# A change to a kernel

A Trainium2 kernel in raw Bass for eight cores. Each change is traced through the code before it is run; then its result is given, and at the end why.

## The inputs

From the reference program:

~~~python
kernel_name = 'mk_flamingo_gated_d2_seqx_r8_7cd373'
~~~

The reference program's inputs, by name, type and shape, before any split over the cores:

~~~text
x: float32 [4, 256, 256]
ctx_512: float32 [4, 256, 64]
g_xattn: float32 [2]
g_ffn: float32 [2]
L0_xattn_q_norm_w: float32 [256]
L0_xattn_k_norm_w: float32 [64]
L0_xattn_w_out: float32 [256, 256]
L0_ffn_w1: float32 [1024, 256]
L0_ffn_b1: float32 [1024]
L0_ffn_w2: float32 [256, 1024]
L0_ffn_b2: float32 [256]
L1_xattn_Wq: float32 [2048, 256]
L1_xattn_w_kc_q: float32 [16, 128, 192]
L1_xattn_w_kc_kv: float32 [16, 128, 64]
L1_xattn_W_qr: float32 [16, 192, 64]
L1_xattn_W_kr: float32 [16, 64, 64]
L1_xattn_Wo: float32 [256, 2048]
L1_ffn_router_w: float32 [64, 256]
L1_ffn_gate_up_proj: float32 [64, 128, 256]
L1_ffn_down_proj: float32 [64, 256, 64]
L1_ffn_shared_gate_w: float32 [64, 256]
L1_ffn_shared_up_w: float32 [64, 256]
L1_ffn_shared_down_w: float32 [256, 64]
L1_ffn_shared_expert_gate_w: float32 [1, 256]
~~~

## The kernel

This version passes the check below. Parts that the changes do not touch are left out, as marked.

~~~python
from contextlib import ExitStack
import numpy as np
import concourse.bass as bass
from concourse import mybir
ALU = mybir.AluOpType
ACT = mybir.ActivationFunctionType
AX = mybir.AxisListType
F32 = mybir.dt.float32
F32R = mybir.dt.float32r
BF16 = mybir.dt.bfloat16
P = 128
CORES = 8
SEQS, T, D = 4, 256, 256
HALVES = T // P
DC = 64
KD = D // P
KT = T // P
EPS = 1e-5
TINY = 1e-5
NEG = -1e30
ROUND = 12582912.0
QH, HD, GROUPS = 16, 16, 4
SETS = QH // GROUPS
STRIP = 2 * HD
HID = 1024
HK = HID // P
HALF = HID // 2
LH, LK, LQ, LR = 16, 128, 192, 64
HP = LH // 2
FCH = 2 * LQ // P
LHALF = LQ // 2
LREST = LHALF - DC
KEYW = 2 * P
FOLDW = (("wqr", KEYW), ("wkr", P), ("wkckv", 2 * DC), ("wo", 2 * D))
QUERYW = (("wq", 2 * D), ("wkcq", 2 * LQ))
E, EI, TOPK = 64, 64, 8
QUAD = 4
QUADS = E // QUAD
QI = QUAD * EI
GW = KD * 2 * QI
QW = GW + 2 * D
RAW_QUADS, OWN_QUADS, FOLD_QUADS = 2, 4, 6
HI_SLOTS = 9
AHEAD = 5
CHUNK = GW // 4
RW = E + 1
SHARED = (("router", KD * RW), ("gate_up", KD * 2 * EI), ("down", D))
PARAMS = (("g", 4), ("qw", D), ("kw", DC), ("b1", HID), ("b2", D))
PARAMS_EARLY = 4 + D + DC
CONSTS = (("cos0", HD), ("sin0", HD), ("cos0k", KT * HD), ("sin0k", KT * HD), ("ident", P), ("causal", T),
          ("cosk", KT * DC), ("sink", KT * DC), ("cosq", FCH * P), ("sinq", FCH * P))
CONSTS_ROPE = 2 * HD + 2 * KT * HD
CONSTS_EARLY = CONSTS_ROPE + P + T
def offsets(table):
    at, out = 0, {}
    for name, w in table:
        out[name] = (at, w)
        at += w
    return out, at
def pair_order(a):
    lo, hi = (a[:, n * LHALF:(n + 1) * LHALF] for n in range(2))
    own = [np.concatenate([lo[j, :DC], hi[j, :DC]]) for j in range(2)]
    return np.stack([*own, np.concatenate([lo[0, DC:], lo[1, DC:], hi[0, DC:], hi[1, DC:]])])
# ... lines 64 to 67 left out
    def put(name, a):
        at, w = tabs[name]
        c[:, at:at + w] = np.asarray(a, f32).reshape(P, w)
    t = np.arange(T, dtype=f32)
    mine = slice(half * P, (half + 1) * P)
    def angles(dim):
        inv = (f32(1.0) / f32(10000.0) ** (np.arange(0, dim, 2, dtype=f32) / f32(dim))).astype(f32)
        return (t[:, None] * inv[None, :]).astype(f32)
    def by_tile(a):
        return a.reshape(KT, P, -1).transpose(1, 0, 2)
    def signed(s):
        h = s.shape[-1] // 2
        return np.concatenate([-s[:, :h], s[:, h:]], -1)
# ... lines 81 to 83 left out
    scale = f32(HD ** -0.5)
# ... lines 85 to 97 left out
LAG = {"heads": 0, "queries": 1, "reduced": 2, "scores": 3, "sums": 3, "scaled": 4, "turned": 5, "values": 6, "output": 7}
C_STEPS = HP + max(LAG.values())
PE_ORDER = ("heads", "turned", "scores", "queries", "output", "values", "reduced")
ACT_ORDER = ("heads", "split", "scores", "values", "reduced")
POOL_ORDER = ("scaled", "queries")
DVE_ORDER = ("turned", "scores", "queries", "sums")
SPLIT_STEPS = range(1, 2 * AHEAD + 1)
SPLIT_AT = {q - 1: q for q in range(AHEAD, QUADS)}
FOLD_KINDS = ("keys", "output")
FOLDS = HP * len(FOLD_KINDS)
FOLDED = {"set 1": 1, "set 2": 2, "set 3": 4, "set 4": 5, "norm": 9, "h1": 12, "turned": 13, "y": 16}
POINTS = list(FOLDED)
FOLD_BANK = (7, 7, 7, 3, 4, 7, 5, 3, 4, 7, 6, 3, 1, 0, 6, 3)
FOLD_BY_DVE = (7, 8, 9, 10, 13, 15)
WARM = {"start": 24, "scores": 4, "attn": 3, "norm": 1, "gelu": 4, "y": 1, "router": 10}
def folds_before(point):
    n = POINTS.index(point)
    return FOLDED[POINTS[n - 1]] if n else 0
def folds_by(dve, end):
    return sum((n in FOLD_BY_DVE) == dve for n in range(end))
def last_fold_in(bank, end=FOLDS):
    return max((n for n in range(end) if FOLD_BANK[n] == bank), default=None)
def at_step(i, stage):
    p = i - LAG[stage]
    return (p,) if 0 <= p < HP else ()
def in_order(stages, i):
    return [(stage, p) for stage in stages for p in at_step(i, stage)]
class OwnSteps:
    def __init__(self, eng, sem):
        self.eng, self.sem, self.n = eng, sem, 0
    def __call__(self, ins):
        self.n += 1
        ins.then_inc(self.sem, 1)
        self.eng.wait_ge(self.sem, self.n)
def flamingo_core(nc, x, ctx, consts, params, wout, w1, w2, fold_w, query_w, shared, experts, out):
    tabs, CONSTW = offsets(CONSTS)
# ... lines 134 to 137 left out
    with ExitStack() as stack:
        def sb(name, shape, dt=F32):
            return stack.enter_context(nc.sbuf_tensor(name, shape, dt))
        def sem(name):
            return stack.enter_context(nc.semaphore(name))
        pair_bank = [stack.enter_context(nc.psum_tensor(f"pair_bank{i}", [P, 2, 512], F32)) for i in range(4)]
        bank = [pair_bank[i // 2][:, i % 2, :] for i in range(8)]
        with ExitStack() as room:
            def rsb(name, shape, dt=F32):
                return room.enter_context(nc.sbuf_tensor(name, shape, dt))
# ... lines 148 to 154 left out
        own_low = sb("own_low", [P, OWN_QUADS * QW], F32R)
        qk_high, mout_high = sb("qk_high", [P, 3 * GW], F32R), sb("mout_high", [P, HP * D], F32R)
        x_sb, ctx_sb = sb("x_sb", [P, D]), sb("ctx_sb", [P, KT, DC])
        c_sb, par = sb("c_sb", [P, CONSTW]), sb("par", [P, PARW])
        tg = sb("tg", [P, 4])
        stats, mv = sb("stats", [P, 6]), sb("mv", [P, 2])
        var_eps, rstd = sb("var_eps", [P, 1]), sb("rstd", [P, 1])
        xn = sb("xn", [P, D])
        filler = sb("filler", [P, 2 * T], BF16)
        ones = sb("ones", [P, P])
        table_warm = sb("table_warm", [P, 8])
        def const(name):
            at, w = tabs[name]
            return c_sb[:, at:at + w]
        def param(name):
            at, w = pars[name]
            return par[:, at:at + w]
        ident = const("ident")
# ... lines 173 to 189 left out
        def lat(p, name):
            room, table, width = (fold_raw, fws, FW) if name in fws else (query_raw, qws, QRW)
            at, w = table[name]
            return room[:, p * width + at:p * width + at + w]
        quad_rooms = ((own_quads[:], own_low[:], OWN_QUADS), (w_raw[:].rearrange("p n w -> p (n w)"), w_low[:], RAW_QUADS),
                      (fold_raw[:], fold_low[:], FOLD_QUADS), (query_raw[:], query_low[:], QUADS))
        def quad_place(q, part):
            for *room, count in quad_rooms:
                if q < count:
                    return room[part][:, q * QW:(q + 1) * QW]
                q -= count
        def quad(q):
            return quad_place(q, 0)
        def quad_lo(q):
            return quad_place(q, 1)
        def sha(name):
            at, w = shas[name]
            return sh_sb[:, at:at + w]
        with ExitStack() as room:
            def rsb(name, shape, dt=F32):
                return room.enter_context(nc.sbuf_tensor(name, shape, dt))
# ... lines 211 to 230 left out
            hT = rsb("hT", [P, KD, P])
# ... lines 232 to 237 left out
            rmax, tsum, tinv, sgate = (rsb(n, [P, 1]) for n in ("rmax", "tsum", "tinv", "sgate"))
            rexp, chosen, comb = rsb("rexp", [P, E]), rsb("chosen", [P, E]), rsb("comb", [P, E])
# ... lines 240 to 249 left out
        def quad_hi(q):
            return hi_slots[q % HI_SLOTS]
        def split_chunks(q):
            return 4 * min(q + 1, AHEAD)
        def split_low(eng, q, lo, hi):
            return eng.tensor_tensor(quad_lo(q)[:, lo:hi], quad(q)[:, lo:hi], quad_hi(q).bitcast(F32)[:, lo:hi],
                                     ALU.subtract)
        def across(a, n):
            return a.unsqueeze(1).broadcast_to([P, n, a.shape[-1]])
# ... lines 259 to 263 left out
        dve_own, pool_own, act_own = sem("dve_own"), sem("pool_own"), sem("act_own")
# ... lines 265 to 283 left out
        c_var, c_root, xc_ready, hT_ready, hT_sb = (sem(n) for n in ("c_var", "c_root", "xc_ready", "hT_ready", "hT_sb"))
        heads_ready, heads_sb, lq_ready, lq_turned, roped, last_roped, qr_ready, q_pair_sb = (
            sem(n) for n in ("heads_ready", "heads_sb", "lq_ready", "lq_turned", "roped", "last_roped", "qr_ready", "q_pair_sb"))
        ls_ready, lneg_ready, lexp_done, linv_ready, lscaled, lpT_ready, lpT_sb, lpv_done = (
            sem(n) for n in ("ls_ready", "lneg_ready", "lexp_done", "linv_ready", "lscaled", "lpT_ready", "lpT_sb", "lpv_done"))
        ctxT_sb, lout_done = sem("ctxT_sb"), sem("lout_done")
        d_var, d_root, xd_ready, hTd_ready, hTd_sb = (sem(n) for n in ("d_var", "d_root", "xd_ready", "hTd_ready", "hTd_sb"))
        logits_ready, rmax_ready, rexp_done, sgate_done = (
            sem(n) for n in ("logits_ready", "rmax_ready", "rexp_done", "sgate_done"))
        gate_ready, silu_done, act_ready, actT_ready, actT_sb, down_done, x4_done = (
            sem(n) for n in ("gate_ready", "silu_done", "act_ready", "actT_ready", "actT_sb", "down_done", "x4_done"))
        e_hi_ready, e_lo_pool, e_lo_dve, hT_hi_ready, hT_lo_ready = (
            sem(n) for n in ("e_hi_ready", "e_lo_pool", "e_lo_dve", "hT_hi_ready", "hT_lo_ready"))
        block = stack.enter_context(nc.Block())
        @block.sync
        def _(sp):
            sp.dma_start(x_sb[:], x).then_inc(x_in, 16)
            sp.dma_start(c_sb[:, 0:CONSTS_ROPE], consts[:, 0:CONSTS_ROPE]).then_inc(rope_in, 16)
            sp.dma_start(c_sb[:, CONSTS_ROPE:CONSTS_EARLY], consts[:, CONSTS_ROPE:CONSTS_EARLY]).then_inc(c_in, 16)
# ... lines 303 to 321 left out
            sp.wait_ge(x4_done, 1)
            sp.dma_start(out, x_sb[:]).then_inc(stored, 16)
            sp.wait_ge(stored, 16)
        @block.gpsimd
        def _(g):
            own = OwnSteps(g, pool_own)
            nc.gpsimd.memset(filler[:], 1.0).then_inc(ones_ready, 1)
            nc.gpsimd.memset(ones[:], 1.0).then_inc(ones_ready, 1)
            nc.gpsimd.memset(k_strips[:], 0.0).then_inc(strips_zero, 1)
            nc.gpsimd.memset(q_strips[:], 0.0).then_inc(strips_zero, 1)
            hw = HD // 2
            kw = param("kw").unsqueeze(1).broadcast_to([P, KT, DC])
            c0k = const("cos0k").rearrange("p (i d) -> p i d", d=HD)
            s0k = const("sin0k").rearrange("p (i d) -> p i d", d=HD)
            by_group = lambda a: a.unsqueeze(2).broadcast_to([P, KT, GROUPS, a.shape[-1]])
# ... lines 337 to 348 left out
            g.wait_ge(strips_zero, 1)
            nc.gpsimd.tensor_tensor(k_strips[:, :, :, 0:HD], grouped(kr), grouped(ktmp), ALU.add).then_inc(kr_ready, 1)
            own(nc.gpsimd.memset(v_strips[:], 0.0))
            own(nc.gpsimd.memset(one_strips[:], 0.0))
            for n in range(2):
                nc.gpsimd.tensor_copy(v_strips[:, :, n, :, n * HD:(n + 1) * HD], ctx_sb[:].rearrange("p i (g d) -> p i g d", d=HD)
                                      ).then_inc(v_ready, 1)
                nc.gpsimd.memset(one_strips[:, n, n * HD:(n + 1) * HD], 1.0).then_inc(v_ready, 1)
            nc.gpsimd.memset(unround[:], -ROUND).then_inc(unround_ready, 1)
            g.wait_ge(w_scale_ready, 1)
            for n in range(KD):
                cols = w_raw[:, 0, n * HID:(n + 1) * HID]
                nc.gpsimd.tensor_scalar(cols, cols, w_scale[:, 0:1], ROUND, ALU.mult, ALU.add).then_inc(w_rounded, 1)
            g.wait_ge(par2_in, 16)
            g.wait_ge(tg_ready, 1)
            own(nc.gpsimd.tensor_tensor(b2_gain[:], param("b2"), tg[:, 2:3].broadcast_to([P, D]), ALU.mult))
            g.wait_ge(w_scale_ready, 2)
            nc.gpsimd.tensor_scalar(w_raw[:, 1], w_raw[:, 1], w_scale[:, 1:2], ROUND, ALU.mult, ALU.add).then_inc(w_rounded, 1)
            g.wait_ge(x1_done, 1)
            nc.gpsimd.tensor_tensor(x_biased[:], x_sb[:], b2_gain[:], ALU.add).then_inc(x_biased_ready, 1)
            g.wait_ge(c2_in, 16)
            half = DC // 2
            cosk = const("cosk").rearrange("p (i d) -> p i d", d=DC)
            sink = const("sink").rearrange("p (i d) -> p i d", d=DC)
            for lo, other in ((0, half), (half, 0)):
                nc.gpsimd.tensor_tensor(kvtmp[:, :, lo:lo + half], ctx_sb[:, :, other:other + half],
                                        sink[:, :, lo:lo + half], ALU.mult)
            own(nc.gpsimd.tensor_tensor(kv_r[:, :, 0:DC], ctx_sb[:], cosk, ALU.mult))
            own(nc.gpsimd.tensor_tensor(kv_r[:, :, 0:DC], kv_r[:, :, 0:DC], kvtmp[:], ALU.add))
            nc.gpsimd.tensor_copy(kv_r[:, :, DC:2 * DC], kv_r[:, :, 0:DC]).then_inc(kv_ready, 1)
            def low_of_half(n):
                g.wait_ge(e_hi_ready, n + 1)
                for c in range(2 * (n % 2), 2 * (n % 2) + 2):
                    split_low(nc.gpsimd, n // 2, c * CHUNK, (c + 1) * CHUNK).then_inc(e_lo_pool, 1)
            def add_turned(p):
                if p < HP - 1:
                    g.wait_ge(lq_turned, p + 1)
                    nc.gpsimd.tensor_tensor(own_cos[p % 2][:], own_cos[p % 2][:], partner_sin[p % 2][:], ALU.add
                                            ).then_inc(roped, 1)
            def scale_probs(p):
                g.wait_ge(linv_ready, p + 1)
                for j in range(2):
                    h = 2 * p + j
                    last = nc.gpsimd.tensor_scalar(probs[p % 4][:, j], probs[p % 4][:, j], linv[:, h:h + 1], 0.0,
                                                   ALU.mult, ALU.add)
                last.then_inc(lscaled, 1)
            stages_pool = {"queries": add_turned, "scaled": scale_probs}
            for i in range(C_STEPS):
                for stage, p in in_order(POOL_ORDER, i):
                    stages_pool[stage](p)
                if 2 <= i < 2 + 2 * AHEAD:
                    low_of_half(i - 2)
        def root(act, var_ready, root_ready):
            act.wait_ge(var_ready, 1)
            nc.scalar.activation(rstd[:], var_eps[:], ACT.Sqrt).then_inc(root_ready, 1)
        warmed = []
        def warm(func):
            n = len(warmed)
            warmed.append(func)
            nc.scalar.activation(table_warm[:, n:n + 1], ones[:, 0:1], func)
        def evacuated(s):
            return s // 2 + 1
        def nums_place(c):
            return bank[6][:, 0:P]
        def sums_place(c):
            return bank[6][:, P:2 * P] if c == 0 else bank[0][:, 0:P]
        def fold_home(n):
            p, kind = n // len(FOLD_KINDS), FOLD_KINDS[n % len(FOLD_KINDS)]
            home = {"keys": qk, "output": mout}[kind][:, p]
            return home, bank[FOLD_BANK[n]][:, 0:home.shape[-1]]
        def folds_at(point, dve):
            return [n for n in range(folds_before(point), FOLDED[point]) if (n in FOLD_BY_DVE) == dve]
        @block.scalar
        def _(act):
# ... lines 423 to 427 left out
            act.wait_ge(k_var, 1)
            nc.scalar.activation(rk[:, 1:], rkr[:, 1:], ACT.Sqrt).then_inc(k_root, 1)
            act.wait_ge(a_var, 1)
            nc.scalar.activation(rk[:, 0:1], rkr[:, 0:1], ACT.Sqrt).then_inc(a_root, 1)
            act.wait_ge(par_in, 16)
            nc.scalar.activation(tg[:], param("g"), ACT.Tanh).then_inc(tg_ready, 1)
            def copy_folds(point):
                for n in folds_at(point, False):
                    act.wait_ge(folded, n + 1)
                    home, src = fold_home(n)
                    nc.scalar.copy(home, src).then_inc(fold_act, 1)
            act.wait_ge(kT_ready, 1)
            nc.scalar.copy(keysT[:], bank[4][:, 0:T]).then_inc(keysT_sb, 1)
            act.wait_ge(qT_ready, 2)
            nc.scalar.copy(qT[:, 2:4].rearrange("p s t -> p (s t)"), bank[6][:, 0:2 * P]).then_inc(qT_sb_act, 1)
            def exps(s):
                if s >= 2:
                    act.wait_ge(pT_ready, 2 * (s - 1))
                for g in range(GROUPS):
                    at = GROUPS * s + g
                    act.wait_ge(negmax_ready, at + 1)
                    nc.scalar.activation(set_probs[s % 2][:, g], masked[s % 2][:, g], ACT.Exp, bias=negmax[:, at:at + 1],
                                         scale=-1.0).then_inc(exp_done, 1)
            def evacuate_pT(s):
                act.wait_ge(pT_ready, 2 * s + 2)
                if s >= 2:
                    act.wait_ge(pv_done, s - 1)
                nc.scalar.copy(set_probsT[s % 2][:, 2:4].rearrange("p g k t -> p (g k t)"), bank[5]).then_inc(pT_sb_act, 1)
            def absolutes(n):
                act.wait_ge(w1_in, 16)
                spare = qk[:, HP // 2:].rearrange("p h c -> p (h c)")[:, 0:HID]
                if n > 0:
                    act.wait_ge(w_abs_act, n)
                nc.scalar.activation(spare, w_raw[:, 0, n * HID:(n + 1) * HID], ACT.Abs, accum_out=w_abs[:, n:n + 1]
                                     ).then_inc(w_abs_act, 1)
# ... lines 463 to 471 left out
            def signs(n, rounded, lo, hi):
                act.wait_ge(w_rounded, rounded)
                return nc.scalar.activation(ternary[:, n * KD * HID + lo:n * KD * HID + hi], w_raw[:, n, lo:hi], ACT.Sign,
                                            bias=unround[:])
# ... lines 476 to 489 left out
            act.wait_ge(hT_turned, 2)
            nc.scalar.activation(hqT[:, 1], bank[5], ACT.Copy, bias=-ROUND).then_inc(hqT_act, 1)
            warm(ACT.Sqrt)
            copy_folds("h1")
            copy_folds("turned")
            act.wait_ge(kvT_ready, 1)
            nc.scalar.copy(keys_c[:], bank[5][:, 0:T]).then_inc(keys_c_sb, 1)
            root(act, c_var, c_root)
            copy_folds("y")
            warm(ACT.Exp)
            def exps_c(p):
                act.wait_ge(lneg_ready, p + 1)
                if p >= 4:
                    act.wait_ge(lpT_ready, p - 3)
                for j in range(2):
                    h = 2 * p + j
                    last = nc.scalar.activation(probs[p % 4][:, j], bank[j][:, 0:T], ACT.Exp, bias=lneg[:, h:h + 1],
                                                accum_out=lsum[:, h:h + 1])
                last.then_inc(lexp_done, 1)
            def evacuate_heads(p):
                act.wait_ge(heads_ready, p + 1)
                if p >= 2:
                    act.wait_ge(lq_ready, p - 1)
                nc.scalar.copy(q_heads[p % 2][:].rearrange("p j t -> p (j t)"), bank[7][:, 0:2 * P]).then_inc(heads_sb, 1)
            def evacuate_q(p):
                act.wait_ge(qr_ready, p + 1)
                if p >= 2:
                    act.wait_ge(ls_ready, p - 1)
                nc.scalar.copy(q_pair[p % 2][:], bank[6][:, 0:P]).then_inc(q_pair_sb, 1)
            def evacuate_ctx(p):
                act.wait_ge(lpv_done, p + 1)
                if p >= 2:
                    act.wait_ge(lout_done, p - 1)
                nc.scalar.copy(ctxT[p % 2][:], bank[5][:, 0:P]).then_inc(ctxT_sb, 1)
            def split_high(q, half):
                act.wait_ge(e_in[q], 16)
                if 5 <= q < 7:
                    act.wait_ge(qr_ready, HP)
                if 7 <= q < HI_SLOTS:
                    act.wait_ge(lout_done, HP)
                if q >= HI_SLOTS:
                    act.wait_ge(gate_ready, q - HI_SLOTS + 2)
                cols = slice(half * GW // 2, (half + 1) * GW // 2)
                nc.scalar.copy(quad_hi(q)[:, cols], quad(q)[:, cols]).then_inc(e_hi_ready, 1)
            stages_act = {"heads": evacuate_heads, "scores": exps_c, "values": evacuate_ctx, "reduced": evacuate_q}
            for i in range(C_STEPS):
                for stage in ACT_ORDER:
                    if stage == "split":
                        for n, step_of_half in enumerate(SPLIT_STEPS):
                            if step_of_half == i:
                                split_high(*divmod(n, 2))
                    else:
                        for p in at_step(i, stage):
                            stages_act[stage](p)
            warm(ACT.Sqrt)
            root(act, d_var, d_root)
            warm(ACT.Exp)
            act.wait_ge(hTd_sb, 1)
            nc.scalar.copy(hT_hi[:].rearrange("p k t -> p (k t)"), hT[:].rearrange("p k t -> p (k t)")).then_inc(hT_hi_ready, 1)
            act.wait_ge(rmax_ready, 1)
            nc.scalar.activation(rexp[:], bank[6][:, 0:E], ACT.Exp, bias=rmax[:, 0:1]).then_inc(rexp_done, 1)
            nc.scalar.activation(sgate[:], bank[6][:, E:RW], ACT.Exp, scale=-1.0).then_inc(sgate_done, 1)
            warm(ACT.Silu)
            def gates(n):
                act.wait_ge(gate_ready, n + 1)
                if n >= 2:
                    act.wait_ge(act_ready, n - 1)
                w = EI if n == 0 else QI
                nc.scalar.activation(silu[n % 2][:, 0:w], bank[n % 3][:, 0:w], ACT.Silu).then_inc(silu_done, 1)
            def evacuate_act(n):
                act.wait_ge(actT_ready, n + 1)
                src = bank[4 + n % 2]
                if n == 0:
                    nc.scalar.copy(actT_shared[:], src[0:EI, 0:P]).then_inc(actT_sb, 1)
                else:
                    if n >= 3:
                        act.wait_ge(down_done, n - 1)
                    nc.scalar.copy(actT[n % 2][:].rearrange("p c t -> p (c t)"), src[:, 0:2 * P]).then_inc(actT_sb, 1)
            for n in range(QUADS + 1):
                if n >= 2:
                    evacuate_act(n - 2)
                if n in SPLIT_AT:
                    split_high(SPLIT_AT[n], 0)
                gates(n)
                if n in SPLIT_AT:
                    split_high(SPLIT_AT[n], 1)
            for n in range(QUADS - 1, QUADS + 1):
                evacuate_act(n)
        @block.tensor
        def _(pe):
            def fold_keys(p, dst):
                for f in range(KEYW // P):
                    last = nc.tensor.matmul(dst[:, f * P:(f + 1) * P], lat(p, "wqr")[:, f * P:(f + 1) * P],
                                            lat(p, "wkr"), start=True, stop=True)
                return last
            def fold_output(p, dst):
                wkckv = lat(p, "wkckv").rearrange("p (j d) -> p j d", j=2)
                wo = lat(p, "wo").rearrange("p (j d) -> p j d", j=2)
                for j in range(2):
                    last = nc.tensor.matmul(dst[j * DC:(j + 1) * DC], wkckv[:, j], wo[:, j], start=True, stop=True)
                return last
            def copied_out(b, end=FOLDS):
                n = last_fold_in(b, end)
                if n is not None:
                    copy_done(n)
            def copy_done(n):
                by_dve = n in FOLD_BY_DVE
                pe.wait_ge(fold_dve if by_dve else fold_act, folds_by(by_dve, n + 1))
# ... lines 598 to 612 left out
            def keep_clock(count, free_bank):
                for _ in range(count):
                    nc.tensor.matmul(free_bank, filler[:, 0:P], filler[:], start=True, stop=True)
# ... lines 616 to 629 left out
            def scores(s):
                if s == 0:
                    pe.wait_ge(keysT_sb, 1)
                    pe.wait_ge(qT_sb_dve, 1)
                else:
                    pe.wait_ge(negmax_ready, GROUPS * s)
                if s == 2:
                    pe.wait_ge(qT_sb_act, 1)
                for g in range(GROUPS):
                    last = nc.tensor.matmul(bank[g][:, 0:T], qT[strip(g), s], keysT[strip(g)], start=True, stop=True)
                last.then_inc(scores_ready, 1)
            def turn_probs(s, half):
                if s >= 1:
                    pe.wait_ge((pT_sb_dve, pT_sb_act)[half], s)
                dst = bank[4 + half].rearrange("p (j k t) -> p j k t", j=2, k=KT)
                for j in range(2):
                    g = 2 * half + j
                    pe.wait_ge(exp_done, GROUPS * s + g + 1)
                    for k in range(KT):
                        last = nc.tensor.transpose(dst[:, j, k], set_probs[s % 2][:, g, k * P:(k + 1) * P], ident)
                last.then_inc(pT_ready, 1)
# ... lines 651 to 674 left out
            def weight_sum(n):
                pe.wait_ge(ones_ready, 2)
                pe.wait_ge((w_abs_act, w_abs_dve)[n], 2)
                for half in range(2):
                    at = 2 * n + half
                    last = nc.tensor.matmul(bank[1 + n][:, 0:1], ones[:], w_abs[:, at:at + 1], start=(half == 0), stop=(half == 1))
                last.then_inc(w_sum_ready, 1)
# ... lines 682 to 746 left out
            def heads(p):
                pe.wait_ge(query_in[p], 16)
                if p == 0:
                    pe.wait_ge(hT_sb, 1)
                else:
                    pe.wait_ge(heads_sb, p)
                wq = lat(p, "wq").rearrange("p (k j l) -> p k j l", k=KD, j=2)
                for j in range(2):
                    for dk in range(KD):
                        last = nc.tensor.matmul(bank[7][:, j * P:(j + 1) * P], wq[:, dk, j], hT[:, dk],
                                                start=(dk == 0), stop=(dk == KD - 1))
                last.then_inc(heads_ready, 1)
            def queries(p):
                pe.wait_ge(heads_sb, p + 1)
                if p >= 1:
                    pe.wait_ge(lq_turned, p)
                w, q = lat(p, "wkcq"), q_heads[p % 2]
                for j in range(2):
                    nc.tensor.matmul(bank[2][:, j * P:(j + 1) * P], w[:, j * P:(j + 1) * P], q[:, j], start=True, stop=True)
                for c in range(4):
                    rows = slice(c * LREST, (c + 1) * LREST)
                    last = nc.tensor.matmul(bank[2][rows, 2 * P:3 * P], w[:, 2 * P + c * LREST:2 * P + (c + 1) * LREST], q[:, c % 2],
                                            start=True, stop=True)
                last.then_inc(lq_ready, 1)
            def reduced(p):
# ... lines 772 to 783 left out
                nc.tensor.matmul(bank[6][:, 0:P], qk[:, p, P:2 * P], own_cos[p % 2][:, 2], start=False, stop=True,
                                 skip_group_check=True).then_inc(qr_ready, 1)
            def scores_c(p):
                if p == 0:
                    copied_out(0)
                    copied_out(1)
                    pe.wait_ge(keys_c_sb, 1)
                pe.wait_ge(q_pair_sb, p + 1)
                if p >= 1:
                    pe.wait_ge(lexp_done, p)
                for j in range(2):
                    rows = slice(j * DC, (j + 1) * DC)
                    last = nc.tensor.matmul(bank[j][:, 0:T], q_pair[p % 2][rows], keys_c[rows], start=True, stop=True)
                last.then_inc(ls_ready, 1)
            def turn_probs_c(p):
                pe.wait_ge(lscaled, p + 1)
                if p >= 1:
                    pe.wait_ge(lpT_sb, p)
                dst = bank[4].rearrange("p (j k t) -> p j k t", j=2, k=KT)
                for j in range(2):
                    for k in range(KT):
                        last = nc.tensor.transpose(dst[:, j, k], probs[p % 4][:, j, k * P:(k + 1) * P], ident)
                last.then_inc(lpT_ready, 1)
            def values_c(p):
                pe.wait_ge(lpT_sb, p + 1)
                if p >= 1:
                    pe.wait_ge(ctxT_sb, p)
                for k in range(KT):
                    for j in range(2):
                        last = nc.tensor.matmul(bank[5][j * DC:(j + 1) * DC, 0:P], kv_r[:, k, 0:DC], probsT[p % 4][:, j, k],
                                                start=(k == 0), stop=(k == KT - 1), skip_group_check=True)
                last.then_inc(lpv_done, 1)
            def output(p):
                pe.wait_ge(ctxT_sb, p + 1)
                copy_done(len(FOLD_KINDS) * p + 1)
                if p == 0:
                    copied_out(3)
                nc.tensor.matmul(bank[3][:, 0:D], ctxT[p % 2][:], mout[:, p], start=(p == 0), stop=(p == HP - 1)
                                 ).then_inc(lout_done, 1)
            stages = {"heads": heads, "queries": queries, "reduced": reduced, "scores": scores_c, "turned": turn_probs_c,
                      "values": values_c, "output": output}
            for i in range(C_STEPS):
                for stage, p in in_order(PE_ORDER, i):
                    stages[stage](p)
            keep_clock(WARM["router"], bank[0])
            pe.wait_ge(xd_ready, 1)
            for k in range(KD):
                last = nc.tensor.transpose(bank[5][:, k * P:(k + 1) * P], xn[:, k * P:(k + 1) * P], ident)
            last.then_inc(hTd_ready, 1)
            pe.wait_ge(sh_in, 16)
            pe.wait_ge(hTd_sb, 1)
            router = sha("router").rearrange("p (k e) -> p k e", k=KD)
            for k in range(KD):
                last = nc.tensor.matmul(bank[6][:, 0:RW], hT[:, k], router[:, k], start=(k == 0), stop=(k == KD - 1))
            last.then_inc(logits_ready, 1)
            def gates_ups(n):
                if n >= 3:
                    pe.wait_ge(act_ready, n - 2)
                if n == 0:
                    w = 2 * EI
                    for k in range(KD):
                        last = nc.tensor.matmul(bank[0][:, 0:w], hT[:, k], sha("gate_up")[:, k * w:(k + 1) * w],
                                                start=(k == 0), stop=(k == KD - 1))
                    last.then_inc(gate_ready, 1)
                    return
                q, w = n - 1, 2 * QI
                pe.wait_ge(hT_hi_ready, 1)
                pe.wait_ge(hT_lo_ready, 1)
                pe.wait_ge(e_hi_ready, 2 * (q + 1))
                products = [(part, quad_hi(q), k) for k in range(KD) for part in (hT_hi, hT_lo)]
                products += [(hT_hi, quad_lo(q), k) for k in range(KD)]
                for i, (h, src, k) in enumerate(products):
                    if i == 2 * KD:
                        pe.wait_ge(e_lo_pool, split_chunks(q))
                        if q >= AHEAD:
                            pe.wait_ge(e_lo_dve, q - AHEAD + 1)
                    last = nc.tensor.matmul(bank[n % 3][:, 0:w], h[:, k], src[:, k * w:(k + 1) * w],
                                            start=(i == 0), stop=(i == len(products) - 1))
                last.then_inc(gate_ready, 1)
            def turn_act(n):
                pe.wait_ge(act_ready, n + 1)
                dst = bank[4 + n % 2]
                if n == 0:
                    last = nc.tensor.transpose(dst[0:EI, 0:P], act_w[0][:, 0:EI], ident)
                else:
                    if n >= 2:
                        pe.wait_ge(actT_sb, n - 1)
                    for c in range(2):
                        last = nc.tensor.transpose(dst[:, c * P:(c + 1) * P], act_w[n % 2][:, c * P:(c + 1) * P], ident)
                last.then_inc(actT_ready, 1)
            def down(n):
                acc = bank[7][:, 0:D]
                pe.wait_ge(actT_sb, n + 1)
                if n == 0:
                    nc.tensor.matmul(acc, actT_shared[:], sha("down")[0:EI], start=True, stop=False).then_inc(down_done, 1)
                    return
                for c in range(2):
                    at = GW + c * D
                    last = nc.tensor.matmul(acc, actT[n % 2][:, c], quad(n - 1)[:, at:at + D], start=False,
                                            stop=(n == QUADS and c == 1))
                last.then_inc(down_done, 1)
            for n in range(QUADS + 4):
                if n in (2, 3):
                    gates_ups(n)
                if 2 <= n <= QUADS + 2:
                    turn_act(n - 2)
                if n not in (2, 3) and n <= QUADS:
                    gates_ups(n)
                if n >= 3:
                    down(n - 3)
        def statistics(own, var_ready):
            own(nc.vector.bn_stats(stats[:], x_sb[:]))
            own(nc.vector.bn_aggr(mv[:], stats[:]))
            nc.vector.tensor_scalar(var_eps[:], mv[:, 1:2], EPS, None, ALU.add).then_inc(var_ready, 1)
        def normalised(own, dve, root_ready, done):
            dve.wait_ge(root_ready, 1)
            own(nc.vector.reciprocal(rstd[:], rstd[:]))
            nc.vector.tensor_scalar(xn[:], x_sb[:], mv[:, 0:1], rstd[:], ALU.subtract, ALU.mult).then_inc(done, 1)
        @block.vector
        def _(dve):
# ... lines 904 to 927 left out
            by_set = lambda a: a[:].rearrange("p (g s) d -> p s g d", g=GROUPS)
            nc.vector.tensor_tensor(q_strips[:, :, :, 0:HD], by_set(qrot), by_set(qtmp), ALU.add).then_inc(q_ready, 1)
            dve.wait_ge(qT_ready, 1)
            nc.vector.tensor_copy(qT[:, 0:2].rearrange("p s t -> p (s t)"), bank[5][:, 0:2 * P]).then_inc(qT_sb_dve, 1)
            def maxima(s):
                dve.wait_ge(scores_ready, s + 1)
                if s == 0:
                    dve.wait_ge(c_in, 16)
                if s >= 2:
                    dve.wait_ge(exp_done, GROUPS * (s - 1))
                for g in range(GROUPS):
                    at = GROUPS * s + g
                    nc.vector.tensor_tensor_reduce(masked[s % 2][:, g], bank[g][:, 0:T], const("causal"), -1.0, -NEG,
                                                   ALU.add, ALU.min, accum_out=negmax[:, at:at + 1]).then_inc(negmax_ready, 1)
            def evacuate_pT(s):
                dve.wait_ge(pT_ready, 2 * s + 1)
                if s >= 2:
                    dve.wait_ge(pv_done, s - 1)
                nc.vector.tensor_copy(set_probsT[s % 2][:, 0:2].rearrange("p g k t -> p (g k t)"), bank[4]).then_inc(pT_sb_dve, 1)
            def normalise_sets(c):
                if c == 0:
                    dve.wait_ge(pv_done, 2)
                dve.wait_ge(sums_ready, c + 1)
                own(nc.vector.reciprocal(psum_inv[:], sums_place(c)))
                dve.wait_ge(pv_done, 2 * c + 2)
                nc.vector.tensor_tensor(oT[:, c], nums_place(c), psum_inv[:], ALU.mult).then_inc(oT_sb, 1)
            def copy_folds(point):
                for n in folds_at(point, True):
                    dve.wait_ge(folded, n + 1)
                    home, src = fold_home(n)
                    nc.vector.tensor_copy(home, src).then_inc(fold_dve, 1)
            def w2_absolutes(n):
                dve.wait_ge(w2_in, 16)
                nc.vector.tensor_reduce(w_abs[:, 2 + n:3 + n], w_raw[:, 1, n * HID:(n + 1) * HID], AX.X, ALU.add,
                                        apply_absolute_value=True).then_inc(w_abs_dve, 1)
            def weight_scale(n):
                dve.wait_ge(w_sum_ready, n + 1)
                own(nc.vector.tensor_scalar(w_mean[:, n:n + 1], bank[1 + n][:, 0:1], 1.0 / (D * HID), TINY, ALU.mult, ALU.max))
                nc.vector.reciprocal(w_scale[:, n:n + 1], w_mean[:, n:n + 1]).then_inc(w_scale_ready, 1)
# ... lines 967 to 1010 left out
            for n in range(2):
                nc.vector.tensor_scalar(h_rnd[:, n], hid[:, n], hscale[:], ROUND, ALU.mult, ALU.add).then_inc(h_rnd_ready, 1)
            own(nc.vector.tensor_scalar(hdeq[:], hstep[:], w2_gain[:], None, ALU.mult))
            dve.wait_ge(hT_turned, 1)
            nc.vector.tensor_scalar(hqT[:, 0], bank[4], -ROUND, None, ALU.add).then_inc(hqT_dve, 1)
            copy_folds("h1")
            copy_folds("turned")
# ... lines 1018 to 1023 left out
            dve.wait_ge(hT_ready, 1)
            nc.vector.tensor_copy(hT[:].rearrange("p k t -> p (k t)"), bank[4][:, 0:D]).then_inc(hT_sb, 1)
            copy_folds("y")
            cosq = const("cosq").rearrange("p (f t) -> p f t", f=FCH)
            sinq = const("sinq").rearrange("p (f t) -> p f t", f=FCH)
            dve.wait_ge(c2_in, 16)
            def turn(p):
# ... lines 1031 to 1038 left out
                nc.vector.tensor_tensor(partner[high], src[low], sinq[low], ALU.mult)
                nc.vector.tensor_tensor(partner[low], src[high], sinq[high], ALU.mult).then_inc(lq_turned, 1)
                if p == HP - 1:
                    dve.wait_ge(lq_turned, HP)
                    nc.vector.tensor_tensor(mine[:], mine[:], partner[:], ALU.add).then_inc(last_roped, 1)
            def maxima_c(p):
                dve.wait_ge(ls_ready, p + 1)
                nc.vector.tensor_reduce(lneg[:, 2 * p:2 * p + 2], pair_bank[0][:, :, 0:T],
                                        AX.X, ALU.max, negate=True).then_inc(lneg_ready, 1)
            def invert_sums(p):
                dve.wait_ge(lexp_done, p + 1)
                heads_of = slice(2 * p, 2 * p + 2)
                nc.vector.reciprocal(linv[:, heads_of], lsum[:, heads_of]).then_inc(linv_ready, 1)
            def evacuate_lpT(p):
                dve.wait_ge(lpT_ready, p + 1)
                if p >= 4:
                    dve.wait_ge(lpv_done, p - 3)
                nc.vector.tensor_copy(probsT[p % 4].rearrange("p j k t -> p (j k t)"), bank[4]).then_inc(lpT_sb, 1)
            stages_dve = {"turned": evacuate_lpT, "scores": maxima_c, "sums": invert_sums, "queries": turn}
            for i in range(C_STEPS):
                for stage, p in in_order(DVE_ORDER, i):
                    stages_dve[stage](p)
            dve.wait_ge(lout_done, HP)
            own(nc.vector.scalar_tensor_tensor(out=x_sb[:], in0=bank[3][:, 0:D], scalar=tg[:, 1:2], in1=x_sb[:],
                                               op0=ALU.mult, op1=ALU.add))
            statistics(own, d_var)
            normalised(own, dve, d_root, xd_ready)
            dve.wait_ge(hTd_ready, 1)
            nc.vector.tensor_copy(hT[:].rearrange("p k t -> p (k t)"), bank[5][:, 0:D]).then_inc(hTd_sb, 1)
            dve.wait_ge(hT_hi_ready, 1)
            nc.vector.tensor_tensor(hT_lo[:], hT[:], hT_hi[:].bitcast(F32), ALU.subtract).then_inc(hT_lo_ready, 1)
            dve.wait_ge(logits_ready, 1)
            nc.vector.tensor_reduce(rmax[:], bank[6][:, 0:E], AX.X, ALU.max, negate=True).then_inc(rmax_ready, 1)
            dve.wait_ge(rexp_done, 1)
            own(nc.vector.max(top8[:], rexp[:]))
            nc.vector.tensor_reduce(tsum[:], top8[:], AX.X, ALU.add)
            own(nc.vector.match_replace(chosen[:], top8[:], rexp[:], -1.0))
            dve.wait_ge(sgate_done, 1)
            nc.vector.reciprocal(tinv[:], tsum[:])
            own(nc.vector.tensor_scalar(sgate[:], sgate[:], 1.0, None, ALU.add))
            nc.vector.reciprocal(sgate[:], sgate[:])
            own(nc.vector.scalar_tensor_tensor(out=comb[:], in0=chosen[:], scalar=0.0, in1=rexp[:],
                                               op0=ALU.is_lt, op1=ALU.mult))
            own(nc.vector.tensor_scalar(comb[:], comb[:], tinv[:], None, ALU.mult))
            def weigh(n):
                dve.wait_ge(silu_done, n + 1)
                if n >= 2:
                    dve.wait_ge(actT_ready, n - 1)
                if n == 0:
                    nc.vector.scalar_tensor_tensor(out=act_w[0][:, 0:EI], in0=silu[0][:, 0:EI], scalar=sgate[:],
                                                   in1=bank[0][:, EI:2 * EI], op0=ALU.mult, op1=ALU.mult
                                                   ).then_inc(act_ready, 1)
                    return
                own(nc.vector.tensor_tensor(act_u[n % 2][:], silu[n % 2][:], bank[n % 3][:, QI:2 * QI], ALU.mult))
                four = comb[:, (n - 1) * QUAD:n * QUAD].unsqueeze(2).broadcast_to([P, QUAD, EI])
                by_expert = lambda a: a[n % 2][:].rearrange("p (e i) -> p e i", e=QUAD)
                nc.vector.tensor_tensor(by_expert(act_w), by_expert(act_u), four, ALU.mult).then_inc(act_ready, 1)
            for n in range(QUADS + 1):
                weigh(n)
                if n in SPLIT_AT:
# ... lines 1099 to 1101 left out
            nc.vector.scalar_tensor_tensor(out=x_sb[:], in0=bank[7][:, 0:D], scalar=tg[:, 3:4], in1=x_sb[:],
                                           op0=ALU.mult, op1=ALU.add).then_inc(x4_done, 1)
def laid_out(f):
    c = np.ascontiguousarray
    def rows(*vs):
        return c(np.broadcast_to(np.concatenate([v.reshape(-1) for v in vs])[None], (P, sum(v.size for v in vs))))
    def kmajor(w):
        return w.T.reshape(-1, P, w.shape[0]).transpose(1, 0, 2)
    def pairs_by_row(w, rows_axis):
        w = w.reshape((HP, 2) + w.shape[1:])
        return w.transpose(0, 2, 1, 3).reshape(HP, w.shape[2], -1)
# ... lines 1113 to 1148 left out
ARGS = ("x", "ctx", "consts", "params", "wout", "w1", "w2", "fold_w", "query_w", "shared", "experts")
def kernel(**inputs):
    import concourse.bacc as bacc
    from concourse.bass_utils import run_bass_kernel_spmd
    nc = bacc.Bacc("TRN2", target_bir_lowering=False, num_devices=CORES)
    per_core = laid_out({k: np.asarray(v) for k, v in inputs.items()})
    args = [nc.dram_tensor(k, per_core[0][k].shape, mybir.dt.from_np(per_core[0][k].dtype), kind="ExternalInput").ap()
            for k in ARGS]
    out = nc.dram_tensor("y", (P, D), F32, kind="ExternalOutput").ap()
    flamingo_core(nc, *args, out)
    r = run_bass_kernel_spmd(nc, per_core, core_ids=list(range(CORES)))
    return np.stack([r.results[core]["y"] for core in range(CORES)]).reshape(SEQS, T, D)
~~~

## The check

Each version is built for the chip and then run in the instruction-level simulator with its race detector on. The run must end, and the outputs must be finite and agree with the reference within bounds. A version can fail by a data race, a semaphore race, a deadlock, NaN or inf, wrong values, a read of memory that it has not written, or a refusal by the build. The simulator fills memory that was never written with NaN and refuses most reads of bytes that still belong to an earlier tile. The race detector takes semaphore waits and drains, with what follows from them, as order. Queue order serves between TensorE's matmuls and transposes, except in the row-tile case below; on another engine it does not order a compute instruction's write after an earlier compute instruction's read, whatever the distance. It also counts as data races, when nothing orders them, two engines on one PSUM bank and 32-partition quadrant, reads included; two matmuls from different row tiles of one tiling mode into one bank and quadrant; and two Pool instructions in which different Q7 cores both read or both write the same 16 partitions, the cores being counted from each operand's start partition. A wait on an engine's compute instruction covers its earlier compute instructions. Most reads of SBUF or PSUM bytes last written under another tensor's name are refused, padding included.

## Change 1, to the kernel above

~~~diff
--- before.py
+++ after.py
@@ -158,7 +158,8 @@
         c_sb, par = sb("c_sb", [P, CONSTW]), sb("par", [P, PARW])
         tg = sb("tg", [P, 4])
         stats, mv = sb("stats", [P, 6]), sb("mv", [P, 2])
-        var_eps, rstd = sb("var_eps", [P, 1]), sb("rstd", [P, 1])
+        var_eps, rstd, minus_rstd, x_sum, sq_sum = (sb(n, [P, 1]) for n in ("var_eps", "rstd", "minus_rstd", "x_sum", "sq_sum"))
+        minus_half, squares = sb("minus_half", [P, 1]), sb("squares", [P, D])
         xn = sb("xn", [P, D])
         filler = sb("filler", [P, 2 * T], BF16)
         ones = sb("ones", [P, P])
@@ -287,7 +288,8 @@
         ls_ready, lneg_ready, lexp_done, linv_ready, lscaled, lpT_ready, lpT_sb, lpv_done = (
             sem(n) for n in ("ls_ready", "lneg_ready", "lexp_done", "linv_ready", "lscaled", "lpT_ready", "lpT_sb", "lpv_done"))
         ctxT_sb, lout_done = sem("ctxT_sb"), sem("lout_done")
-        d_var, d_root, xd_ready, hTd_ready, hTd_sb = (sem(n) for n in ("d_var", "d_root", "xd_ready", "hTd_ready", "hTd_sb"))
+        d_var, d_root, xd_ready, hTd_ready, hTd_dve, hTd_act = (
+            sem(n) for n in ("d_var", "d_root", "xd_ready", "hTd_ready", "hTd_dve", "hTd_act"))
         logits_ready, rmax_ready, rexp_done, sgate_done = (
             sem(n) for n in ("logits_ready", "rmax_ready", "rexp_done", "sgate_done"))
         gate_ready, silu_done, act_ready, actT_ready, actT_sb, down_done, x4_done = (
@@ -327,6 +329,7 @@
             own = OwnSteps(g, pool_own)
             nc.gpsimd.memset(filler[:], 1.0).then_inc(ones_ready, 1)
             nc.gpsimd.memset(ones[:], 1.0).then_inc(ones_ready, 1)
+            own(nc.gpsimd.memset(minus_half[:], -0.5))
             nc.gpsimd.memset(k_strips[:], 0.0).then_inc(strips_zero, 1)
             nc.gpsimd.memset(q_strips[:], 0.0).then_inc(strips_zero, 1)
             hw = HD // 2
@@ -376,6 +379,11 @@
             own(nc.gpsimd.tensor_tensor(kv_r[:, :, 0:DC], ctx_sb[:], cosk, ALU.mult))
             own(nc.gpsimd.tensor_tensor(kv_r[:, :, 0:DC], kv_r[:, :, 0:DC], kvtmp[:], ALU.add))
             nc.gpsimd.tensor_copy(kv_r[:, :, DC:2 * DC], kv_r[:, :, 0:DC]).then_inc(kv_ready, 1)
+            def inverse_deviation(sum_ready, root_ready):
+                g.wait_ge(sum_ready, 1)
+                own(nc.gpsimd.tensor_scalar(var_eps[:], sq_sum[:], 1.0 / D, D * D * EPS, ALU.mult, ALU.add))
+                last = nc.gpsimd.tensor_tensor(rstd[:], var_eps[:], minus_half[:], ALU.pow)
+                last.then_inc(root_ready, 1)
             def low_of_half(n):
                 g.wait_ge(e_hi_ready, n + 1)
                 for c in range(2 * (n % 2), 2 * (n % 2) + 2):
@@ -398,6 +406,9 @@
                     stages_pool[stage](p)
                 if 2 <= i < 2 + 2 * AHEAD:
                     low_of_half(i - 2)
+            inverse_deviation(d_var, d_root)
+            g.wait_ge(d_root, 1)
+            nc.gpsimd.tensor_scalar(minus_rstd[:], rstd[:], -1.0, 0.0, ALU.mult, ALU.add).then_inc(d_root, 1)
         def root(act, var_ready, root_ready):
             act.wait_ge(var_ready, 1)
             nc.scalar.activation(rstd[:], var_eps[:], ACT.Sqrt).then_inc(root_ready, 1)
@@ -541,21 +552,24 @@
                     else:
                         for p in at_step(i, stage):
                             stages_act[stage](p)
-            warm(ACT.Sqrt)
-            root(act, d_var, d_root)
-            warm(ACT.Exp)
-            act.wait_ge(hTd_sb, 1)
+            act.wait_ge(xd_ready, 1)
+            nc.scalar.activation(squares[:], xn[:], ACT.Square, accum_out=sq_sum[:]).then_inc(d_var, 1)
+            act.wait_ge(hTd_ready, 2)
+            nc.scalar.copy(hT[:, 1], bank[4][:, 0:P]).then_inc(hTd_act, 1)
+            act.wait_ge(hTd_dve, 1)
+            act.wait_ge(hTd_act, 1)
             nc.scalar.copy(hT_hi[:].rearrange("p k t -> p (k t)"), hT[:].rearrange("p k t -> p (k t)")).then_inc(hT_hi_ready, 1)
             act.wait_ge(rmax_ready, 1)
-            nc.scalar.activation(rexp[:], bank[6][:, 0:E], ACT.Exp, bias=rmax[:, 0:1]).then_inc(rexp_done, 1)
-            nc.scalar.activation(sgate[:], bank[6][:, E:RW], ACT.Exp, scale=-1.0).then_inc(sgate_done, 1)
+            nc.scalar.activation(rexp[:], bank[6][:, 0:E], ACT.Exp, bias=rmax[:, 0:1], scale=rstd[:]).then_inc(rexp_done, 1)
+            act.wait_ge(d_root, 2)
+            nc.scalar.activation(sgate[:], bank[6][:, E:RW], ACT.Exp, scale=minus_rstd[:]).then_inc(sgate_done, 1)
             warm(ACT.Silu)
             def gates(n):
                 act.wait_ge(gate_ready, n + 1)
                 if n >= 2:
                     act.wait_ge(act_ready, n - 1)
                 w = EI if n == 0 else QI
-                nc.scalar.activation(silu[n % 2][:, 0:w], bank[n % 3][:, 0:w], ACT.Silu).then_inc(silu_done, 1)
+                nc.scalar.activation(silu[n % 2][:, 0:w], bank[n % 4][:, 0:w], ACT.Silu, scale=rstd[:]).then_inc(silu_done, 1)
             def evacuate_act(n):
                 act.wait_ge(actT_ready, n + 1)
                 src = bank[4 + n % 2]
@@ -566,11 +580,14 @@
                         act.wait_ge(down_done, n - 1)
                     nc.scalar.copy(actT[n % 2][:].rearrange("p c t -> p (c t)"), src[:, 0:2 * P]).then_inc(actT_sb, 1)
             for n in range(QUADS + 1):
+                if n == 2:
+                    gates(n)
                 if n >= 2:
                     evacuate_act(n - 2)
                 if n in SPLIT_AT:
                     split_high(SPLIT_AT[n], 0)
-                gates(n)
+                if n != 2:
+                    gates(n)
                 if n in SPLIT_AT:
                     split_high(SPLIT_AT[n], 1)
             for n in range(QUADS - 1, QUADS + 1):
@@ -828,17 +845,17 @@
             keep_clock(WARM["router"], bank[0])
             pe.wait_ge(xd_ready, 1)
             for k in range(KD):
-                last = nc.tensor.transpose(bank[5][:, k * P:(k + 1) * P], xn[:, k * P:(k + 1) * P], ident)
-            last.then_inc(hTd_ready, 1)
+                nc.tensor.transpose(bank[5 - k][:, 0:P], xn[:, k * P:(k + 1) * P], ident).then_inc(hTd_ready, 1)
             pe.wait_ge(sh_in, 16)
-            pe.wait_ge(hTd_sb, 1)
+            pe.wait_ge(hTd_dve, 1)
+            pe.wait_ge(hTd_act, 1)
             router = sha("router").rearrange("p (k e) -> p k e", k=KD)
             for k in range(KD):
                 last = nc.tensor.matmul(bank[6][:, 0:RW], hT[:, k], router[:, k], start=(k == 0), stop=(k == KD - 1))
             last.then_inc(logits_ready, 1)
             def gates_ups(n):
-                if n >= 3:
-                    pe.wait_ge(act_ready, n - 2)
+                if n >= 4:
+                    pe.wait_ge(act_ready, n - 3)
                 if n == 0:
                     w = 2 * EI
                     for k in range(KD):
@@ -857,7 +874,7 @@
                         pe.wait_ge(e_lo_pool, split_chunks(q))
                         if q >= AHEAD:
                             pe.wait_ge(e_lo_dve, q - AHEAD + 1)
-                    last = nc.tensor.matmul(bank[n % 3][:, 0:w], h[:, k], src[:, k * w:(k + 1) * w],
+                    last = nc.tensor.matmul(bank[n % 4][:, 0:w], h[:, k], src[:, k * w:(k + 1) * w],
                                             start=(i == 0), stop=(i == len(products) - 1))
                 last.then_inc(gate_ready, 1)
             def turn_act(n):
@@ -883,8 +900,9 @@
                                             stop=(n == QUADS and c == 1))
                 last.then_inc(down_done, 1)
             for n in range(QUADS + 4):
-                if n in (2, 3):
-                    gates_ups(n)
+                if n == 2:
+                    gates_ups(2)
+                    gates_ups(3)
                 if 2 <= n <= QUADS + 2:
                     turn_act(n - 2)
                 if n not in (2, 3) and n <= QUADS:
@@ -1060,15 +1078,17 @@
                     stages_dve[stage](p)
             dve.wait_ge(lout_done, HP)
             own(nc.vector.scalar_tensor_tensor(out=x_sb[:], in0=bank[3][:, 0:D], scalar=tg[:, 1:2], in1=x_sb[:],
-                                               op0=ALU.mult, op1=ALU.add))
-            statistics(own, d_var)
-            normalised(own, dve, d_root, xd_ready)
+                                               op0=ALU.mult, op1=ALU.add, accum_out=x_sum[:]))
+            nc.vector.tensor_scalar(xn[:], x_sb[:], float(D), x_sum[:], ALU.mult, ALU.subtract).then_inc(xd_ready, 1)
             dve.wait_ge(hTd_ready, 1)
-            nc.vector.tensor_copy(hT[:].rearrange("p k t -> p (k t)"), bank[5][:, 0:D]).then_inc(hTd_sb, 1)
+            nc.vector.tensor_copy(hT[:, 0], bank[5][:, 0:P]).then_inc(hTd_dve, 1)
             dve.wait_ge(hT_hi_ready, 1)
+            dve.wait_ge(hTd_act, 1)
             nc.vector.tensor_tensor(hT_lo[:], hT[:], hT_hi[:].bitcast(F32), ALU.subtract).then_inc(hT_lo_ready, 1)
             dve.wait_ge(logits_ready, 1)
-            nc.vector.tensor_reduce(rmax[:], bank[6][:, 0:E], AX.X, ALU.max, negate=True).then_inc(rmax_ready, 1)
+            own(nc.vector.tensor_reduce(rmax[:], bank[6][:, 0:E], AX.X, ALU.max, negate=True))
+            dve.wait_ge(d_root, 1)
+            nc.vector.tensor_scalar(rmax[:], rmax[:], rstd[:], None, ALU.mult).then_inc(rmax_ready, 1)
             dve.wait_ge(rexp_done, 1)
             own(nc.vector.max(top8[:], rexp[:]))
             nc.vector.tensor_reduce(tsum[:], top8[:], AX.X, ALU.add)
@@ -1079,7 +1099,8 @@
             nc.vector.reciprocal(sgate[:], sgate[:])
             own(nc.vector.scalar_tensor_tensor(out=comb[:], in0=chosen[:], scalar=0.0, in1=rexp[:],
                                                op0=ALU.is_lt, op1=ALU.mult))
-            own(nc.vector.tensor_scalar(comb[:], comb[:], tinv[:], None, ALU.mult))
+            nc.vector.tensor_scalar(sgate[:], sgate[:], rstd[:], None, ALU.mult)
+            own(nc.vector.tensor_scalar(comb[:], comb[:], tinv[:], rstd[:], ALU.mult, ALU.mult))
             def weigh(n):
                 dve.wait_ge(silu_done, n + 1)
                 if n >= 2:
@@ -1089,7 +1110,7 @@
                                                    in1=bank[0][:, EI:2 * EI], op0=ALU.mult, op1=ALU.mult
                                                    ).then_inc(act_ready, 1)
                     return
-                own(nc.vector.tensor_tensor(act_u[n % 2][:], silu[n % 2][:], bank[n % 3][:, QI:2 * QI], ALU.mult))
+                own(nc.vector.tensor_tensor(act_u[n % 2][:], silu[n % 2][:], bank[n % 4][:, QI:2 * QI], ALU.mult))
                 four = comb[:, (n - 1) * QUAD:n * QUAD].unsqueeze(2).broadcast_to([P, QUAD, EI])
                 by_expert = lambda a: a[n % 2][:].rearrange("p (e i) -> p e i", e=QUAD)
                 nc.vector.tensor_tensor(by_expert(act_w), by_expert(act_u), four, ALU.mult).then_inc(act_ready, 1)
~~~

### Trace

1. The diff, in order:
   - New tiles `minus_rstd`, `x_sum`, `sq_sum`, `minus_half` ([P,1]) and `squares` ([P,256], 1 KiB per partition).
   - Semaphore `hTd_sb` becomes `hTd_dve` and `hTd_act`.
   - Pool gets a memset of `minus_half`, `inverse_deviation` (writes `var_eps`, `rstd`), and `minus_rstd` with a second `d_root`.
   - ACT drops `root(act, d_var, d_root)` and two warms. It adds a Square with `sq_sum`, a copy of bank 4 to `hT[:,1]`, and `scale=rstd` or `minus_rstd`. `gates` uses `bank[n % 4]`, and `gates(2)` moves ahead of `evacuate_act(0)`.
   - PE transposes into banks 5 and 4 and increments twice. `gates_ups` uses four banks and waits `act_ready` n-3 from n=4. `gates_ups(3)` is issued in trip 2.
   - DVE gets `x_sum` through `accum_out`, an unnormalised `xn`, a split copy of hT, and scaling of `rmax`, `sgate` and `comb`.

2. Is the algebra the same normalisation? `xn` = 256·x − sum = D(x−mean). `sq_sum` = D²·D·var. Times 1/D plus `D * D * EPS` gives D²(var+eps), and the power −0.5 gives 1/(D·std). So `rstd`·`xn` is the old normalised value. The float32r high/low split keeps its relative precision.

3. Is every linear output scaled once?
   - Router: exp(rstd·logit + rmax), where `rmax` is −max multiplied by `rstd` on DVE.
   - Shared gate: exp(−rstd·z), plus 1, reciprocal, then times `rstd` for the unscaled up half.
   - Routed: Silu has `scale=rstd[:]`, and `comb` carries `tinv` and `rstd` for the up half.
   - Each gate and each up gets one factor.

4. `x_sum`: the `scalar_tensor_tensor` has op1 add and an accumulator output. Whether the builder folds with add or with op1, the result is a sum. Its `own` waits before `tensor_scalar(xn[:], x_sb[:], float(D), x_sum[:], ...)` reads both results. The Trainium skill's vector page warns that a same-engine statistic used as the next scalar can be stale; the semaphore wait removes that.

5. Does Pool's chain read finished bytes? ACT's Square increments `d_var` to 1, and Pool waits for 1. `own` follows the `var_eps` write. `minus_half` was written first thing under `own`, and its name is read only by the pow. Then `last.then_inc(root_ready, 1)`, `g.wait_ge(d_root, 1)`, and the −1 multiply increments to 2. All operands are SBUF [P,1] tiles starting at partition 0, so the Q7 cores match. The skill does not say whether pow is legal in a Pool `tensor_tensor`; this remains a residual risk.

6. Can Pool overwrite `var_eps` or `rstd` while the earlier use is live? ACT's `root(act, c_var, c_root)` reads `var_eps` and writes `rstd` before its Square on the same engine, so the wait on `d_var` covers it. DVE's earlier normalisation read of `rstd` precedes `xd_ready`, on which the Square waited. The old bytes are free.

7. Are `d_root` waits ambiguous? The increments are 1 then 2, the second issued only after the first was seen. DVE waits for 1, ACT for 2. ACT's Exp reads `rstd` after `rmax_ready`, which DVE increments after its own `d_root` wait. `sgate` waits for 2. No wait can be met by a wrong increment.

8. Transposes: k=0 goes to `bank[5]`, k=1 to `bank[4]`, each incrementing `hTd_ready`. PE matmuls complete in program order, so the value 1 means bank 5. DVE reads bank 5 while PE may still write bank 4, a different bank. ACT waits 2 and reads bank 4. Are the banks free beforehand? Bank 4 was last read by `evacuate_lpT(7)`, and `values_c(7)` waited `lpT_sb` 8. Bank 5 was last read by `evacuate_ctx(7)`, and `output(7)` waited `ctxT_sb` 8. Both are clear before the transposes.

9. The removed `hTd_sb` waits:
   - PE before the router waits both new semaphores.
   - ACT before `hT_hi` waits both, its own copy included.
   - DVE before `hT_lo` waits `hT_hi_ready` and `hTd_act`; its own copy is covered through ACT's wait on `hTd_dve`.
   - The overwrites of hT follow `hTd_ready`, which covers PE's earlier `heads` reads.
   - `turn_act(0)` rewrites bank 4 after PE's `hTd_act` wait, and `turn_act(1)` rewrites bank 5 after `hTd_dve`.

10. Bank rotation:
    - n=0,1,2,3 use banks 0 to 3 with no reuse wait.
    - Bank 3 held the accumulated output. DVE's read of it is under `own` before `xd_ready`, which PE waited on, and that read followed `lout_done` 8.
    - Bank 2's last reader was DVE's `turn`, earlier on DVE, and bank 1's score readers are likewise behind.
    - n=4 reuses bank 0 after `act_ready` 1, which is `weigh(0)`, itself after ACT's Silu.
    - n=9 reuses bank 1 after `act_ready` 6, `weigh(5)` done.
    - n=16 reuses bank 0 after 13, `weigh(12)` done.
    - Readers in `gates` and `weigh` use the same n % 4.

11. Does the new order lock?
    - PE trip 2 runs `gates_ups(2)`, `gates_ups(3)`, `turn_act(0)`. `gates_ups(3)` has q=2 and needs `e_hi_ready` 6 and `e_lo_pool` 12, both supplied in the C loop of ten halves.
    - ACT `gates(2)` needs `gate_ready` 3 and `act_ready` 1. The latter comes from `weigh(0)`, which needs only `silu_done` 1.
    - `evacuate_act(0)` then needs `turn_act(0)`, which needs no later ACT result.
    - Trip 3 runs `turn_act(1)` and `down(0)`; `down(0)` needs `actT_sb` 1.
    - For n=6, q=5 is split on ACT at n=4, around `gates(4)`, whose `gate_ready` 5 comes earlier on PE. Last trips: q=15 is split at n=14, and `gates_ups(16)` comes after.
    - High slot reuse for q=9 still waits `gate_ready` 2. No cycle.

12. Buffers in the tail: `gates(2)` rewrites `silu[0]` after `act_ready` 1. `weigh(2)` rewrites `act_w[0]` after `actT_ready` 1. `evacuate_act` still waits `down_done` from n=3.

13. DVE neighbours: `sgate` reciprocal is followed by the `own` on the `comb` selection, whose wait covers it before `sgate * rstd`. The last `own` on `comb` covers that multiply before `weigh(0)`. `rmax` is rewritten in place only after its `own`. Two pointer scalars `tinv` and `rstd` share fp32, as required.

14. ACT neighbours: Square reads `xn` beside PE, reads only. The ScalarE page allows a per-partition pointer scale, and missing table loads are placed by the compiler. `squares` is a fresh outer name.

15. Space grows by about 1.1 KiB and semaphores by one; the full totals cannot be formed because tile lines are left out. The hidden `turn`, `reduced` and folds are not touched by the diff.

16. No fault emerged. The riskiest new access is the write of bank 3 by `gates_ups(3)` without a wait of its own, closed by `pe.wait_ge(xd_ready, 1)` after DVE's awaited read. Residual doubts are pow on Pool and the unseen space total. The forecast is a pass.

Verdict before the run: it passes the check (chance of passing: 85 in 100).

### Result

The version passed the check. It also gave the right result on a Trainium2 chip.

## Why change 1 passed

A near version failed with a data race:

~~~text
RaceCondition: Single-core race (core 0)
READ(rstd) without proper synchronization with prior op WRITE(rstd) which is Pool instruction #78, but this READ is only synchronized with Pool instructions through #77.
Prior Instruction I-229 :  PL TensorTensor wait:S[pool_own]>=10 out=[dt.float32@rstd_set:[[1, 128], [1, 1]]] in=[dt.float32@var_eps_set:[[1, 128], [1, 1]], dt.float32@minus_half_set:[[1, 128], [1, 1]]] op=AluOpType.pow  update:S[d_root]++1
[cut]
~~~

From that version to this one:

~~~diff
--- before.py
+++ after.py
@@ -408,4 +408,5 @@
                     low_of_half(i - 2)
             inverse_deviation(d_var, d_root)
+            g.wait_ge(d_root, 1)
             nc.gpsimd.tensor_scalar(minus_rstd[:], rstd[:], -1.0, 0.0, ALU.mult, ALU.add).then_inc(d_root, 1)
         def root(act, var_ready, root_ready):
~~~

The easiest place to break was the pair of neighbouring Pool instructions on `rstd`. `inverse_deviation` writes it with `nc.gpsimd.tensor_tensor(rstd[:], var_eps[:], minus_half[:], ALU.pow)`, which carries only `last.then_inc(root_ready, 1)` and no `own` wait. The next Pool instruction reads `rstd` to form `minus_rstd`. `g.wait_ge(d_root, 1)` stands between them and waits for the pow's completion.

The near version lacks exactly that line. Its message names the pow, Pool instruction #78 (I-229), as the write, with `update:S[d_root]++1`. It says the read is synchronized only through #77. That fits the `own` wait on the `var_eps` write, printed as `wait:S[pool_own]>=10`. The part of the message shown does not name the reader. It is the `minus_rstd` multiply: the one line that differs is a wait just before it, no other later Pool instruction reads `rstd`, and with that line the race is gone.

The deciding rule comes from the check and its message: Pool queue order is not completion. The GPSIMD page gives measured stale reads only where a different Q7 core wrote the partitions. Here both operands start at partition 0, so each core reads its own share, and harm to the near version on a chip is not run and unclear.

The other readers of `rstd` are ordered too: DVE waits `d_root` 1, and ACT's Exp follows `rmax_ready`.

The trace in hindsight. The forecast was right. Step 5 decided it: it quoted `g.wait_ge(d_root, 1)` between the pow and the multiply, the one line whose absence makes the near version race. Step 7 added that the increments 1 and 2 cannot be confused. Recounted and holding: `act_ready` 1, 6 and 13 for n = 4, 9 and 16; `e_hi_ready` 6 and `e_lo_pool` 12 for `gates_ups(3)`; `gate_ready` 2 for q = 9. Step 15 rested on left-out tile lines. The result settles both open doubts: the build accepts pow in a Pool `tensor_tensor` and the space suffices, and the chip run gave the right result.

To carry over. When a change moves a short dependent chain onto the Pool engine, check each neighbouring write and read of one tile for an explicit drain or a wait on the completion semaphore of the writer, or of a later Pool compute instruction before the read, including where that semaphore was meant for other engines.
